# A change to a kernel

A Trainium2 kernel in raw Bass for eight cores. Each change is traced through the code before it is run; then its result is given, and at the end why.

## The inputs

From the reference program:

~~~python
kernel_name = 'mk_prb_d1_jaxref_1024_2b498a'
def setup_inputs(seed: int = 0):
    np.random.seed(seed)
    _w = jnp.asarray
    def _L0_attn_setup():
        import jax, jax.numpy as jnp
        import numpy as np
        B, S, D_IN, D_OUT = (4, 2048, 1024, 1024)
        key = jax.random.key(seed)
        ks = jax.random.split(key, 7)
        return {'X': jax.random.normal(ks[0], (B, S, D_IN), dtype=jnp.float32), 'Wq': jax.random.normal(ks[1], (D_IN, D_OUT), dtype=jnp.float32) * (1.0 / np.sqrt(D_IN)), 'bq': jax.random.normal(ks[2], (D_OUT,), dtype=jnp.float32) * 0.02, 'Wk': jax.random.normal(ks[3], (D_IN, D_OUT), dtype=jnp.float32) * (1.0 / np.sqrt(D_IN)), 'bk': jax.random.normal(ks[4], (D_OUT,), dtype=jnp.float32) * 0.02, 'Wv': jax.random.normal(ks[5], (D_IN, D_OUT), dtype=jnp.float32) * (1.0 / np.sqrt(D_IN)), 'bv': jax.random.normal(ks[6], (D_OUT,), dtype=jnp.float32) * 0.02}
    _L0_attn_in = _L0_attn_setup()
    def _L0_ffn_setup():
        import jax, jax.numpy as jnp
        import numpy as np
        EMB = 1024
        FF = 4 * EMB
        def _ternary(w):
            scale = jnp.maximum(jnp.mean(jnp.abs(w)), 1e-08)
            w_t = jnp.clip(jnp.round(w / scale), -1.0, 1.0)
            return w + jax.lax.stop_gradient(w_t - w)
        key = jax.random.key(seed)
        kx, k1, k2, kb1, kb2 = jax.random.split(key, 5)
        x = jax.random.normal(kx, (4, 2048, EMB), dtype=jnp.float32)
        lim1 = 1.0 / np.sqrt(EMB)
        lim2 = 1.0 / np.sqrt(FF)
        W1 = jax.random.uniform(k1, (FF, EMB), jnp.float32, -lim1, lim1)
        b1 = jax.random.uniform(kb1, (FF,), jnp.float32, -lim1, lim1)
        W2 = jax.random.uniform(k2, (EMB, FF), jnp.float32, -lim2, lim2)
        b2 = jax.random.uniform(kb2, (EMB,), jnp.float32, -lim2, lim2)
        return {'x': x, 'W1': W1, 'b1': b1, 'W2': W2, 'b2': b2}
    _L0_ffn_in = _L0_ffn_setup()
    _d = {
        "L0_attn_X": _L0_attn_in["X"],
        "L0_attn_Wq": _L0_attn_in["Wq"],
        "L0_attn_bq": _L0_attn_in["bq"],
        "L0_attn_Wk": _L0_attn_in["Wk"],
        "L0_attn_bk": _L0_attn_in["bk"],
        "L0_attn_Wv": _L0_attn_in["Wv"],
        "L0_attn_bv": _L0_attn_in["bv"],
        "L0_ffn_W1": _L0_ffn_in["W1"],
        "L0_ffn_b1": _L0_ffn_in["b1"],
        "L0_ffn_W2": _L0_ffn_in["W2"],
        "L0_ffn_b2": _L0_ffn_in["b2"],
    }
    _x0 = _d["L0_attn_X"]
    _d["L0_attn_X"] = jax.random.normal(jax.random.fold_in(jax.random.key(seed), 1), (16, 4096, 1024), dtype=_x0.dtype)
    del _x0
    return _d
~~~

## The kernel

This version passes the check below. Lines that stand in the diff are not repeated here, as marked.

~~~python
import numpy as np
import ml_dtypes
from contextlib import ExitStack
import concourse.bass as bass
import concourse.mybir as mybir
from concourse.bass_utils import run_bass_kernel_spmd
F32 = mybir.dt.float32
BF16 = mybir.dt.bfloat16
FP8 = mybir.dt.float8e4
AF = mybir.ActivationFunctionType
ALU = mybir.AluOpType
AX = mybir.AxisListType
D = 1024
FF = 4096
NJ = 8
NFT = 32
INV = 1.0 / 32.0
G = 8
NZ = 10
class Steps:
    def __init__(self, eng, sem):
        self.eng = eng
        self.sem = sem
        self.n = 0
    def mark(self, ins):
        ins.then_inc(self.sem, 1)
        self.n += 1
    def settle(self):
        self.eng.wait_ge(self.sem, self.n)
def build_program(nc, B, SEQ):
    NG = B * G
    NT = 4 * NG
    ROWS = B * SEQ
    assert SEQ == G * 512 and B == 2
    x_h = nc.dram_tensor("x", [ROWS, D], F32, kind="ExternalInput")
    wqt_h = nc.dram_tensor("wqt", [D, D], F32, kind="ExternalInput")
    wkt_h = nc.dram_tensor("wkt", [D, D], F32, kind="ExternalInput")
    wv_h = nc.dram_tensor("wv", [D, D], F32, kind="ExternalInput")
    w1t_h = nc.dram_tensor("w1t", [D, FF], F32, kind="ExternalInput")
    w2t_h = nc.dram_tensor("w2t", [FF, D], F32, kind="ExternalInput")
    bq_h = nc.dram_tensor("bq_l", [128, 8], F32, kind="ExternalInput")
    bk_h = nc.dram_tensor("bk_l", [128, 8], F32, kind="ExternalInput")
    b1_h = nc.dram_tensor("b1_l", [128, 32], F32, kind="ExternalInput")
    bv_h = nc.dram_tensor("bv_r", [1, D], F32, kind="ExternalInput")
    b2_h = nc.dram_tensor("b2_r", [1, D], F32, kind="ExternalInput")
    id_h = nc.dram_tensor("ident", [128, 128], BF16, kind="ExternalInput")
    tril_h = nc.dram_tensor("trilw", [128, 512], BF16, kind="ExternalInput")
    nmi_h = nc.dram_tensor("nm_init", [128, 32 * NZ], F32, kind="ExternalInput")
    zi_h = nc.dram_tensor("z_init", [128, 32 * NZ], F32, kind="ExternalInput")
    out_h = nc.dram_tensor("out", [ROWS, D], F32, kind="ExternalOutput")
    xs_h = nc.dram_tensor("xs", [G * 128, 4096], BF16, kind="Internal")
    ctx = ExitStack()
    def sb(name, shape, dt):
        return ctx.enter_context(nc.sbuf_tensor(name, shape, dt))
    def sem(name):
        return ctx.enter_context(nc.semaphore(name))
    xnt = sb("xnt", [128, G * 4096], BF16)
    w1s = sb("w1s", [128, NJ * FF], FP8)
    w2s = sb("w2s", [128, NFT * D], FP8)
    r1 = sb("r1", [128, 16384], BF16)
    r2 = sb("r2", [128, 9216], F32)
    r3 = sb("r3", [128, 2048], F32)
    b1l = sb("b1l", [128, 32], F32)
    bql = sb("bql", [128, 8], F32)
    bkl = sb("bkl", [128, 8], F32)
    bqb = sb("bqb", [128, 8], BF16)
    csb = sb("csb", [128, 8], F32)
    kap = sb("kap", [128, 1], F32)
    ident = sb("ident_sb", [128, 128], BF16)
    bst = sb("bst", [128, 4 * 12], F32)
    mv = sb("mv", [128, 4 * 2], F32)
    vpe = sb("vpe", [128, 4], F32)
    lnv = sb("lnv", [128, 4], F32)
    rstd = sb("rstd", [128, 4], F32)
    dd = sb("dd", [128, NT], F32)
    rr = sb("rr", [128, NT], F32)
    mrow = sb("mrow", [128, 32], F32)
    zrow = sb("zrow", [128, 32], F32)
    rz = sb("rz", [128, 32], F32)
    thr = sb("thr", [128, 4], F32)
    acc = sb("acc", [128, 64], F32)
    csum = sb("csum", [128, 2], F32)
    ones = sb("ones_sb", [128, 128], F32)
# ... lines 84 to 89 stand in the diff
    xld = r2[:, 0:4096]
    xnb = r2[:, 4096:6144].bitcast(BF16)
    stg = r2[:, 6144:9216]
    xo = r2[:, 0:5120]
    wv = r2[:, 5120:9216].bitcast(BF16)
    wbk = r3[:, 0:1024]
    trilw = r3[:, 1024:1280].bitcast(BF16)
    nm = r3[:, 1280:1280 + 32 * NZ]
    zc = r3[:, 1600:1600 + 32 * NZ]
    bvb = r3[:, 0:1024]
    b2b = r3[:, 1024:2048]
    ps = ctx.enter_context(nc.psum_tensor("ps", [128, 8 * 512], F32))
    def bank(b, w=512):
        return ps[:, b * 512:b * 512 + w]
# ... lines 104 to 112 stand in the diff
    d_wv = sem("d_wv")
    d_bb = sem("d_bb")
    d_xr = [sem(f"d_xr{i}") for i in range(8)]
    d_xo = [sem(f"d_xo{i}") for i in range(5)]
    d_out = [sem(f"d_out{i}") for i in range(5)]
    pe_t = sem("pe_t")
    pe_b = sem("pe_b")
    pe_a = sem("pe_a")
    pe_c = sem("pe_c")
    pe_q = sem("pe_q")
    pe_s = sem("pe_s")
    pe_r = sem("pe_r")
    pe_h = sem("pe_h")
# ... lines 126 to 131 stand in the diff
    a_q = sem("a_q")
    a_e = sem("a_e")
    a_abs = sem("a_abs")
    a_f = sem("a_f")
    a_h = sem("a_h")
    v_own = sem("v_own")
    v_bk = sem("v_bk")
    v_var = sem("v_var")
# ... lines 140 to 146 stand in the diff
    v_thr = sem("v_thr")
    v_w = sem("v_w")
    v_m = sem("v_m")
# ... lines 150 to 165 stand in the diff
            return w1t_h.ap()[j * 128:(j + 1) * 128, q * 1024:(q + 1) * 1024]
        return w2t_h.ap()[(k - 32) * 128:(k - 31) * 128, :]
    def w_dst(k):
# ... lines 169 to 200 stand in the diff
            sp.dma_start(xo[:, (k % 5) * 1024:(k % 5 + 1) * 1024], x_rows(q)).then_inc(d_xo[k % 5], 16)
        for k in range(5):
            load_xo(k)
        sp.wait_ge(v_fin, 2)
        sp.dma_start(bvb, bv_h.ap().to_broadcast([128, D])).then_inc(d_bb, 16)
        sp.dma_start(b2b, b2_h.ap().to_broadcast([128, D])).then_inc(d_bb, 16)
        for k in range(NT):
            q = 4 * order[k // 4] + k % 4
            sp.wait_ge(v_o, 2 * k + 2)
            sp.dma_start(out_h.ap()[q * 128:(q + 1) * 128, :], xo[:, (k % 5) * 1024:(k % 5 + 1) * 1024]
                         ).then_inc(d_out[k % 5], 16)
            if k % 4 == 3 and k // 4 < G:
                m = k // 4
                sp.wait_ge(pe_o, 2 * k + 2)
                sp.wait_ge(d_xs, 16 * G)
                sp.dma_start(xnt[:, m * 4096:(m + 1) * 4096], xs_h.ap()[m * 128:(m + 1) * 128, :]).then_inc(d_xr[m], 16)
            if k + 5 < NT:
                sp.wait_ge(d_out[k % 5], 16 * (k // 5 + 1))
                load_xo(k + 5)
# ... lines 220 to 243 stand in the diff
        for k in range(NT):
            gp.wait_ge(d_xo[k % 5], 16 * (k // 5 + 1))
            xt = xo[:, (k % 5) * 1024:(k % 5 + 1) * 1024]
            gp.tensor_tensor(xt, xt, b2b, ALU.add).then_inc(p_add, 1)
    def vector_prog(v):
# ... lines 249 to 258 stand in the diff
            own.settle()
            v.tensor_scalar(vpe[:], mv[:].rearrange("p (i k) -> p i k", k=2)[:, :, 1], 1e-5, None, ALU.add
                            ).then_inc(v_var, 1)
        def norm(n):
            v.wait_ge(a_rs, n + 1)
# ... lines 264 to 284 stand in the diff
                v.wait_ge(pe_t, q + 1)
                v.tensor_copy(slot[:, :, i * 128:(i + 1) * 128],
                              bank16(4 + q % 2).rearrange("p (j c) -> p j c", j=NJ)).then_inc(v_xt, 1)
        def term(n, m):
            b, g = divmod(n, G)
            c, qp = divmod(m - tb(n), 4)
            tile = 4 * g + qp
            w = 512 if c < g else (qp + 1) * 128
            src = bank(m % 4, w)
# ... lines 294 to 333 stand in the diff
            own.settle()
            own.mark(v.tensor_reduce(mrow[:], nm3, axis=AX.X, op=ALU.min))
            own.settle()
            v.tensor_tensor(nm3, nm3, mrow[:].unsqueeze(2).to_broadcast([128, 32, NZ]), ALU.subtract).then_inc(v_m, 1)
            v.wait_ge(a_f, b + 1)
            own.mark(v.tensor_tensor(zc, zc, nm, ALU.mult))
            own.settle()
            own.mark(v.tensor_reduce(zrow[:], zc3, axis=AX.X, op=ALU.add))
            own.settle()
            own.mark(v.reciprocal(rz[:], zrow[:]))
# ... lines 344 to 407 stand in the diff
        def rcol(k):
            c = 4 * order[k // 4] + k % 4
            return rr[:, c:c + 1]
        def xtile(k):
            return xo[:, (k % 5) * 1024:(k % 5 + 1) * 1024]
        def bias(k):
            v.wait_ge(p_add, k + 1)
            own.mark(v.scalar_tensor_tensor(xtile(k), bvb, rcol(k), xtile(k), ALU.mult, ALU.add))
        bias(0)
        for k in range(NT):
            v.wait_ge(pe_v, k + 1)
            own.settle()
            v.scalar_tensor_tensor(xtile(k), ps[:, 6 * 512:8 * 512], rcol(k), xtile(k), ALU.mult, ALU.add
                                   ).then_inc(v_v, 1)
            if k + 1 < NT:
                bias(k + 1)
            v.wait_ge(v_v, k + 1)
            for h in range(2):
                v.wait_ge(pe_o, 2 * k + h + 1)
                xh = xtile(k)[:, h * 512:(h + 1) * 512]
                v.tensor_tensor(xh, bank(2 * (k % 2) + h), xh, ALU.add).then_inc(v_o, 1)
    def scalar_prog(a):
        own = Steps(a, a_own)
        def rstds(n):
            a.wait_ge(v_var, n + 1)
            if n >= 1:
                a.wait_ge(v_xn, 4 * n)
            own.mark(a.activation(lnv[:], vpe[:], AF.Ln))
            own.settle()
            a.activation(rstd[:], lnv[:], AF.Exp, scale=-0.5).then_inc(a_rs, 1)
        def term(n, m):
            b, g = divmod(n, G)
            c, qp = divmod(m - tb(n), 4)
            w = 512 if c < g else (qp + 1) * 128
            col = (4 * g + qp) * NZ + (c if c < g else G)
            a.wait_ge(v_mx, m + 1)
# ... lines 444 to 495 stand in the diff
                a.wait_ge(pe_h, m + 1)
                a.activation(ht[:, f * 512:(f + 1) * 512], bank(4 + f % 2), AF.Gelu, bias=b1l[:, f:f + 1]).then_inc(a_h, 1)
    def tensor_prog(t):
        def transposes(n):
            for i in range(4):
                q = 4 * n + i
                t.wait_ge(v_xn, q + 1)
                if q >= 2:
                    t.wait_ge(v_xt, q - 1)
                for j in range(NJ):
                    k = t.transpose(bank16(4 + q % 2)[:, j * 128:(j + 1) * 128],
                                    xnb[:, i * 1024 + j * 128:i * 1024 + (j + 1) * 128], ident[:])
                k.then_inc(pe_t, 1)
        def queries(n):
            slot = (n % G) * 4096
# ... lines 511 to 516 stand in the diff
                    k = t.matmul(bank(6 + m % 2), aw[:, j * 1024 + e * 128:j * 1024 + (e + 1) * 128],
                                 xnt[:, slot + j * 512:slot + (j + 1) * 512], start=j == 0, stop=j == NJ - 1)
                k.then_inc(pe_q, 1)
        def scores(n, c):
            g = n % G
            for qp in range(4):
                m = tb(n) + 4 * c + qp
                w = 512 if c < g else (qp + 1) * 128
                if m >= 4:
                    t.wait_ge(a_e, m - 3)
                for j in range(NJ):
                    o = (n % 2) * 4096 + j * 512 + qp * 128
# ... lines 529 to 600 stand in the diff
            n = order[i]
            slot = (n % G) * 4096
            if n < G:
                t.wait_ge(d_xr[n], 16)
            for f in range(NFT):
                m = i * NFT + f
                if m >= 2:
                    t.wait_ge(a_h, m - 1)
                for j in range(NJ):
                    k = t.matmul(bank(4 + f % 2), w1s[:, j * FF + f * 128:j * FF + (f + 1) * 128],
                                 xnt[:, slot + j * 512:slot + (j + 1) * 512], start=j == 0, stop=j == NJ - 1)
                k.then_inc(pe_h, 1)
            for r in range(4):
                q = 4 * i + r
                if q == 0:
                    t.wait_ge(d_wv, 16)
                    t.wait_ge(a_e, tb(NG - 1) + 4 * G)
                else:
                    t.wait_ge(v_v, q)
                for h in range(2):
                    for j in range(NJ):
                        k = t.matmul(bank(6 + h), xnt[:, slot + j * 512 + r * 128:slot + j * 512 + (r + 1) * 128],
                                     wv[:, j * 1024 + h * 512:j * 1024 + (h + 1) * 512], start=j == 0, stop=j == NJ - 1)
                k.then_inc(pe_v, 1)
                if r == 0:
                    t.wait_ge(a_h, (i + 1) * NFT)
                for h in range(2):
                    if q >= 2:
                        t.wait_ge(v_o, 2 * (q - 2) + h + 1)
                    for f in range(NFT):
                        k = t.matmul(bank(2 * (q % 2) + h), ht[:, f * 512 + r * 128:f * 512 + (r + 1) * 128],
                                     w2s[:, f * 1024 + h * 512:f * 1024 + (h + 1) * 512], start=f == 0, stop=f == NFT - 1)
                    k.then_inc(pe_o, 1)
    blk = ctx.enter_context(nc.Block())
    blk.sync(sync_prog)
    blk.gpsimd(pool_prog)
    blk.vector(vector_prog)
    blk.scalar(scalar_prog)
    blk.tensor(tensor_prog)
    ctx.close()
    return nc
def _host_inputs(L0_attn_Wq, L0_attn_bq, L0_attn_Wk, L0_attn_bk, L0_attn_Wv, L0_attn_bv,
                 L0_ffn_W1, L0_ffn_b1, L0_ffn_W2, L0_ffn_b2):
    f32 = lambda a: np.ascontiguousarray(np.asarray(a, dtype=np.float32))
    trilw = np.ones((128, 512), dtype=ml_dtypes.bfloat16)
    trilw[:, 384:] = np.tril(np.ones((128, 128), dtype=ml_dtypes.bfloat16))
    nm_init = np.full((128, 32, NZ), 1e30, dtype=np.float32)
    z_init = np.zeros((128, 32, NZ), dtype=np.float32)
    for t in range(31):
        nm_init[:, t, NZ - 1] = 0.0
        z_init[:, t, NZ - 1] = 4096 - 128 * (t + 1)
    common = {
        "wqt": f32(np.asarray(L0_attn_Wq).T), "wkt": f32(np.asarray(L0_attn_Wk).T), "wv": f32(L0_attn_Wv),
        "w1t": f32(np.asarray(L0_ffn_W1).T), "w2t": f32(np.asarray(L0_ffn_W2).T),
        "bq_l": f32(np.asarray(L0_attn_bq).reshape(8, 128).T),
        "bk_l": f32(np.asarray(L0_attn_bk).reshape(8, 128).T),
        "b1_l": f32(np.asarray(L0_ffn_b1).reshape(32, 128).T),
        "bv_r": f32(np.asarray(L0_attn_bv).reshape(1, D)),
        "b2_r": f32(np.asarray(L0_ffn_b2).reshape(1, D)),
        "ident": np.eye(128, dtype=ml_dtypes.bfloat16),
        "trilw": trilw,
        "nm_init": nm_init.reshape(128, 32 * NZ),
        "z_init": z_init.reshape(128, 32 * NZ),
    }
    return common
def kernel(L0_attn_X, L0_attn_Wq, L0_attn_bq, L0_attn_Wk, L0_attn_bk,
           L0_attn_Wv, L0_attn_bv, L0_ffn_W1, L0_ffn_b1, L0_ffn_W2, L0_ffn_b2):
    NB, SEQ, _ = L0_attn_X.shape
    ncores = 8
    bpc = NB // ncores
    X = np.ascontiguousarray(np.asarray(L0_attn_X, dtype=np.float32)).reshape(NB * SEQ, D)
    common = _host_inputs(L0_attn_Wq, L0_attn_bq, L0_attn_Wk, L0_attn_bk, L0_attn_Wv,
                          L0_attn_bv, L0_ffn_W1, L0_ffn_b1, L0_ffn_W2, L0_ffn_b2)
    nc = bass.Bass("TRN2", target_bir_lowering=False)
    build_program(nc, bpc, SEQ)
    in_maps = []
    for c in range(ncores):
        m = dict(common)
        m["x"] = np.ascontiguousarray(X[c * bpc * SEQ:(c + 1) * bpc * SEQ, :])
        in_maps.append(m)
    res = run_bass_kernel_spmd(nc, in_maps, core_ids=list(range(ncores)))
    out = np.concatenate([np.asarray(r["out"]) for r in res.results], axis=0)
    return out.reshape(NB, SEQ, D)
~~~

## The check

Each version is built for the chip and then run in the instruction-level simulator with its race detector on. The run must end, and the outputs must be finite and agree with the reference within bounds. A version can fail by a data race, a semaphore race, a deadlock, NaN or inf, wrong values, a read of memory that it has not written, or a refusal by the build. The simulator fills memory that was never written with NaN and refuses most reads of bytes that still belong to an earlier tile.

## Change 1, to the kernel above

~~~diff
--- before.py
+++ after.py
@@ -84,6 +84,9 @@
     wq = w1s[:, 0:16384].bitcast(BF16)
     wk = w1s[:, 16384:32768].bitcast(BF16)
     bkb = w2s[:, 0:2048].bitcast(BF16)
+    wqf = xnt[:, 16384:32768].bitcast(F32)
+    wkf = [xnt[:, 8192:16384].bitcast(F32), w2s[:, 16384:32768].bitcast(F32)]
+    absb = w2s[:].bitcast(F32)
     aw = r1[:, 0:8192]
     qt = r1[:, 8192:16384]
     ht = r1
@@ -104,9 +107,12 @@
     def bank16(b):
         return ps[:, b * 512:(b + 1) * 512].bitcast(BF16)
     d_c = sem("d_c")
-    d_wq = [sem(f"d_wq{i}") for i in range(2)]
-    d_wk = [sem(f"d_wk{i}") for i in range(4)]
-    d_x = [sem(f"d_x{i}") for i in range(4)]
+    d_b = sem("d_b")
+    d_wq = [sem(f"d_wq{i}") for i in range(8)]
+    d_wk = [sem(f"d_wk{i}") for i in range(16)]
+    d_x = [sem(f"d_x{i}") for i in range(8)]
+    d_xf = [sem(f"d_xf{i}") for i in range(4)]
+    d_abs = [sem(f"d_abs{i}") for i in range(6)]
     d_stg = [sem(f"d_stg{i}") for i in range(3)]
     d_xs = sem("d_xs")
     d_ini = [sem("d_ini0"), sem("d_ini1")]
@@ -126,6 +132,8 @@
     pe_v = sem("pe_v")
     pe_o = sem("pe_o")
     a_own = sem("a_own")
+    a_wq = sem("a_wq")
+    a_dot = sem("a_dot")
     a_rs = sem("a_rs")
     a_a = sem("a_a")
     a_c = sem("a_c")
@@ -140,7 +148,8 @@
     v_xn = sem("v_xn")
     v_xt = sem("v_xt")
     v_wbk = sem("v_wbk")
-    v_dot = sem("v_dot")
+    v_wk = sem("v_wk")
+    v_kap = sem("v_kap")
     v_a = sem("v_a")
     v_mx = sem("v_mx")
     v_cs = sem("v_cs")
@@ -150,16 +159,20 @@
     v_fin = sem("v_fin")
     v_v = sem("v_v")
     v_o = sem("v_o")
+    p_wk = sem("p_wk")
+    p_dot = sem("p_dot")
     p_add = sem("p_add")
     def tb(n):
         b, g = divmod(n, G)
         return b * 4 * 36 + 2 * g * (g + 1)
-    def abs_tiles(m):
-        lo, hi = tb(1), tb(7)
-        return [k for k in range(64) if lo + k * (hi - 4 - lo) // 64 == m]
-    def tern_tiles(m):
-        lo, hi = tb(7) + 4, tb(15) + 24
-        return [k for k in range(64) if lo + k * (hi - lo) // 64 == m]
+    abs_terms = {}
+    for k in range(32):
+        abs_terms.setdefault(k * (tb(5) - 4) // 32, []).append(k)
+        abs_terms.setdefault(tb(5) + k * (tb(8) - tb(5) - 6) // 32, []).append(32 + k)
+    tern_terms = {}
+    tern_span = list(range(tb(5) + 1, tb(8) - 2)) + list(range(tb(11), tb(16) - 6))
+    for k in range(64):
+        tern_terms.setdefault(tern_span[k * len(tern_span) // 64], []).append(k)
     def w_src(k):
         if k < 32:
             j, q = divmod(k, 4)
@@ -169,32 +182,70 @@
         return w1s[:, k * 1024:(k + 1) * 1024] if k < 32 else w2s[:, (k - 32) * 1024:(k - 31) * 1024]
     def x_rows(q):
         return x_h.ap()[q * 128:(q + 1) * 128, :]
+    def x_slot(q):
+        return q % 8 if q < 24 else q % 4
+    def x_use(q):
+        return q // 8 + (x_slot(q) >= 4) if q < 24 else 2 + (q - 24) // 4 + 1
+    def x_tile(q):
+        s = x_slot(q)
+        if s == 7:
+            return absb[:, 1024:2048]
+        o = s * 1024 if s < 4 else 6144 + (s - 4) * 1024
+        return r2[:, o:o + 1024]
+    def ln_of(n):
+        g = n % G
+        if n + 3 < NG and n not in (G - 2, G - 1):
+            return [(n + 3, min(4, 4 * g + 4), min(8, 4 * g + 4))]
+        if n == G - 2:
+            return [(G + 1, 12, None)]
+        if n == G - 1:
+            return [(G + 1, None, 6), (G + 2, 20, 24)]
+        return []
+    def dots_in(n):
+        at = []
+        for m, _, kn in ln_of(n):
+            if kn is not None:
+                for i in range(4):
+                    k = kn + 4 + 2 * i
+                    if k < 4 * (n % G) + 4 and not (n == G - 1 and m == G + 2):
+                        at.append((4 * m + i, k))
+        return at
+    def dots_late(n):
+        early = [q for q, _ in dots_in(n)]
+        return [4 * m + i for m, _, kn in ln_of(n) if kn is not None for i in range(4) if 4 * m + i not in early]
+    A_REST = [(6, 0, 6), (7, 0, 7), (0, 1, 0), (1, 1, 1), (2, 1, 2), (3, 1, 3), (4, 1, 6), (5, 1, 7), (6, 1, 0), (7, 1, 1)]
     order = list(range(G, NG)) + list(range(G))
     def sync_prog(sp):
         def load_x(n):
-            for i in range(4):
-                q = 4 * n + i
-                if q >= 4:
-                    sp.wait_ge(v_dot, q - 3)
-                sp.dma_start(xld[:, i * 1024:(i + 1) * 1024], x_rows(q)).then_inc(d_x[i], 16)
-        load_x(0)
-        for dst, src in ((ident[:], id_h.ap()), (bql[:], bq_h.ap()), (bkl[:], bk_h.ap()), (b1l[:], b1_h.ap()),
-                         (trilw, tril_h.ap())):
-            sp.dma_start(dst, src).then_inc(d_c, 16)
+            for q in range(4 * n, 4 * n + 4):
+                if q >= 8:
+                    sp.wait_ge(a_dot, q - 8 + 1 if q < 28 else q - 4 + 1)
+                sp.dma_start(x_tile(q), x_rows(q)).then_inc(d_x[x_slot(q)], 16)
+        def keep(n):
+            sp.wait_ge(v_xt, 4 * n + 4)
+            sp.dma_start(xs_h.ap()[n * 128:(n + 1) * 128, :], xnt[:, n * 4096:(n + 1) * 4096]).then_inc(d_xs, 16)
+        for o in range(8):
+            sp.dma_start(wqf[:, o * 1024:(o + 1) * 1024], wqt_h.ap()[o * 128:(o + 1) * 128, :]).then_inc(d_wq[o], 16)
+        for o in range(8):
+            sp.dma_start(wkf[o // 4][:, (o % 4) * 1024 + 512:(o % 4) * 1024 + 1024],
+                         wkt_h.ap()[o * 128:(o + 1) * 128, 512:1024]).then_inc(d_wk[8 + o], 16)
         sp.dma_start(nm, nmi_h.ap()).then_inc(d_ini[0], 16)
         sp.dma_start(zc, zi_h.ap()).then_inc(d_ini[1], 16)
         load_x(1)
+        load_x(2)
+        keep(0)
+        keep(1)
+        load_x(3)
         for n in range(NG):
-            if n < G:
-                sp.wait_ge(v_xt, 4 * n + 4)
-                sp.dma_start(xs_h.ap()[n * 128:(n + 1) * 128, :], xnt[:, n * 4096:(n + 1) * 4096]).then_inc(d_xs, 16)
-            if n + 2 < NG:
-                load_x(n + 2)
+            if n + 2 < G:
+                keep(n + 2)
             if n == G - 1:
                 sp.wait_ge(v_fin, 1)
                 sp.dma_start(nm, nmi_h.ap()).then_inc(d_ini[0], 16)
                 sp.dma_start(zc, zi_h.ap()).then_inc(d_ini[1], 16)
-        sp.wait_ge(v_dot, NT)
+            if n + 4 < NG:
+                load_x(n + 4)
+        sp.wait_ge(a_dot, NT)
         sp.wait_ge(pe_t, NT)
         def load_xo(k):
             q = 4 * order[k // 4] + k % 4
@@ -220,24 +271,57 @@
         for s in range(5):
             sp.wait_ge(d_out[s], 16 * ((NT - 1 - s) // 5 + 1))
     def pool_prog(gp):
-        for i in range(2):
-            gp.dma_start(wq[:, i * 4096:(i + 1) * 4096].rearrange("p (o c) -> p o c", o=4),
-                         wqt_h.ap()[i * 512:(i + 1) * 512, :].rearrange("(o p) c -> p o c", p=128)).then_inc(d_wq[i], 16)
-        for i in range(4):
-            gp.dma_start(wk[:, i * 2048:(i + 1) * 2048].rearrange("p (o c) -> p o c", o=2),
-                         wkt_h.ap()[i * 256:(i + 1) * 256, :].rearrange("(o p) c -> p o c", p=128)).then_inc(d_wk[i], 16)
-        for k in range(128):
+        def products(n):
+            for i in range(4):
+                q = 4 * n + i
+                gp.wait_ge(v_xn, q + 1)
+                gp.tensor_tensor(x_tile(q), xnb[:, i * 1024:(i + 1) * 1024], wbk, ALU.mult).then_inc(p_dot, 1)
+        def load_abs(k):
+            if k >= 6:
+                gp.wait_ge(a_abs, k - 5)
+            s = 2 + k % 6
+            gp.dma_start(absb[:, s * 1024:(s + 1) * 1024], w_src(k)).then_inc(d_abs[k % 6], 16)
+        def load_tern(k):
             if k >= 3:
-                if k - 3 < 64:
-                    gp.wait_ge(a_abs, k - 2)
-                else:
-                    gp.wait_ge(v_w, k - 3 - 63)
-            else:
-                gp.wait_ge(d_wk[3], 16)
-            gp.dma_start(stg[:, (k % 3) * 1024:(k % 3 + 1) * 1024], w_src(k % 64)).then_inc(d_stg[k % 3], 16)
+                gp.wait_ge(v_w, k - 2)
+            gp.dma_start(stg[:, (k % 3) * 1024:(k % 3 + 1) * 1024], w_src(k)).then_inc(d_stg[k % 3], 16)
+        for dst, src in ((bql[:], bq_h.ap()), (bkl[:], bk_h.ap())):
+            gp.dma_start(dst, src).then_inc(d_b, 16)
+        for q in range(4):
+            gp.dma_start(x_tile(q), x_rows(q)).then_inc(d_xf[q], 16)
+        for dst, src in ((ident[:], id_h.ap()), (b1l[:], b1_h.ap()), (trilw, tril_h.ap())):
+            gp.dma_start(dst, src).then_inc(d_c, 16)
+        for o in range(8):
+            gp.wait_ge(d_wk[8 + o], 16)
+            gp.tensor_copy(wk[:, o * 1024 + 512:(o + 1) * 1024],
+                           wkf[o // 4][:, (o % 4) * 1024 + 512:(o % 4) * 1024 + 1024]).then_inc(p_wk, 1)
+        gp.wait_ge(p_wk, 8)
+        gp.wait_ge(v_wk, 8)
+        for k in range(6):
+            load_abs(k)
+        gp.wait_ge(v_wbk, 2)
+        products(0)
+        products(1)
+        products(2)
+        for n in range(NG):
+            if n == 5:
+                gp.wait_ge(a_dot, 24)
+                for k in range(3):
+                    load_tern(k)
+            for k in range(4 * (n % G) + 5):
+                for m, _, kn in ln_of(n):
+                    if k == kn:
+                        products(m)
+                if k < 4 * (n % G) + 4:
+                    for i in abs_terms.get(tb(n) + k, []):
+                        if i + 6 < 64:
+                            load_abs(i + 6)
+                    for i in tern_terms.get(tb(n) + k, []):
+                        if i + 3 < 64:
+                            load_tern(i + 3)
         gp.wait_ge(v_w, 64)
         gp.wait_ge(pe_t, NT)
-        gp.wait_ge(v_dot, NT)
+        gp.wait_ge(a_dot, NT)
         gp.dma_start(wv.rearrange("p (j c) -> p j c", j=NJ),
                      wv_h.ap().rearrange("(j p) c -> p j c", p=128)).then_inc(d_wv, 16)
         gp.wait_ge(d_bb, 32)
@@ -249,10 +333,13 @@
         own = Steps(v, v_own)
         def stats(n):
             for i in range(4):
-                v.wait_ge(d_x[i], 16 * (n + 1))
+                q = 4 * n + i
+                if n == 0:
+                    v.wait_ge(d_xf[i], 16)
+                else:
+                    v.wait_ge(d_x[x_slot(q)], 16 * x_use(q))
                 for h in range(2):
-                    own.mark(v.bn_stats(bst[:, i * 12 + h * 6:i * 12 + h * 6 + 6],
-                                        xld[:, i * 1024 + h * 512:i * 1024 + (h + 1) * 512]))
+                    own.mark(v.bn_stats(bst[:, i * 12 + h * 6:i * 12 + h * 6 + 6], x_tile(q)[:, h * 512:(h + 1) * 512]))
             own.settle()
             for i in range(4):
                 own.mark(v.bn_aggr(mv[:, 2 * i:2 * i + 2], bst[:, i * 12:(i + 1) * 12]))
@@ -264,21 +351,16 @@
             for i in range(4):
                 if n >= 1:
                     v.wait_ge(pe_t, 4 * (n - 1) + i + 1)
-                    v.wait_ge(v_dot, 4 * (n - 1) + i + 1)
-                v.tensor_scalar(xnb[:, i * 1024:(i + 1) * 1024], xld[:, i * 1024:(i + 1) * 1024], mv[:, 2 * i:2 * i + 1],
+                    v.wait_ge(p_dot, 4 * (n - 1) + i + 1)
+                v.tensor_scalar(xnb[:, i * 1024:(i + 1) * 1024], x_tile(4 * n + i), mv[:, 2 * i:2 * i + 1],
                                 rstd[:, i:i + 1], ALU.subtract, ALU.mult).then_inc(v_xn, 1)
-        def dots(n):
-            for i in range(4):
-                q = 4 * n + i
-                v.wait_ge(v_xn, q + 1)
-                v.scalar_tensor_tensor(xld[:, i * 1024:(i + 1) * 1024], xnb[:, i * 1024:(i + 1) * 1024], 1.0, wbk,
-                                       ALU.bypass, ALU.mult, accum_out=dd[:, q:q + 1]).then_inc(v_dot, 1)
-            v.wait_ge(v_dot, 4 * n + 4)
-            own.mark(v.tensor_scalar(dd[:, 4 * n:4 * n + 4], dd[:, 4 * n:4 * n + 4], kap[:, 0:1], None, ALU.add))
         def evac_t(n):
             g = n % G
             if n >= G:
                 v.wait_ge(d_xs, 16 * (g + 1))
+            elif n >= 2:
+                v.wait_ge(a_wq, 8)
+                v.wait_ge(p_wk, 8)
             slot = xnt[:, g * 4096:(g + 1) * 4096].rearrange("p (j c) -> p j c", j=NJ)
             for i in range(4):
                 q = 4 * n + i
@@ -294,40 +376,37 @@
             v.wait_ge(pe_s, m + 1)
             col = tile * NZ + (c if c < g else G)
             if c == g:
+                v.wait_ge(a_dot, 4 * n + qp + 1)
                 own.mark(v.scalar_tensor_tensor(src, src, dd[:, 4 * n + qp:4 * n + qp + 1], trilw[:, 512 - w:512],
                                                 ALU.add, ALU.mult))
                 own.settle()
             v.reduce_max(nm[:, col:col + 1], src, axis=AX.X, negate=True).then_inc(v_mx, 1)
         def ternary(k):
-            n = 64 + k
-            src = stg[:, (n % 3) * 1024:(n % 3 + 1) * 1024]
+            src = stg[:, (k % 3) * 1024:(k % 3 + 1) * 1024]
             w = k // 32
-            v.wait_ge(d_stg[n % 3], 16 * (n // 3 + 1))
+            v.wait_ge(d_stg[k % 3], 16 * (k // 3 + 1))
             own.mark(v.tensor_scalar(w_dst(k), src, thr[:, 2 * w + 1:2 * w + 2], None, ALU.is_lt,
                                  saturate=False))
             own.settle()
             v.scalar_tensor_tensor(w_dst(k), src, thr[:, 2 * w:2 * w + 1], w_dst(k), ALU.is_gt, ALU.subtract,
                                    saturate=False
                                    ).then_inc(v_w, 1)
-        def thresholds():
-            v.wait_ge(a_abs, 64)
-            for w in range(2):
-                v.reduce_sum(csum[:, w:w + 1], acc[:, 32 * w:32 * w + 32], axis=AX.X).then_inc(v_cs, 1)
-            v.wait_ge(pe_r, 1)
+        def thresholds(w):
+            v.wait_ge(a_abs, 32 * w + 32)
+            v.reduce_sum(csum[:, w:w + 1], acc[:, 32 * w:32 * w + 32], axis=AX.X).then_inc(v_cs, 1)
+            v.wait_ge(pe_r, w + 1)
             nw = float(FF * D)
-            for w in range(2):
-                own.mark(v.tensor_scalar(thr[:, 2 * w:2 * w + 1], bank(4)[:, w:w + 1], 0.5 / nw, 0.5e-8, ALU.mult, ALU.max))
-            own.settle()
-            for w in range(2):
-                v.tensor_scalar(thr[:, 2 * w + 1:2 * w + 2], thr[:, 2 * w:2 * w + 1], -1.0, None, ALU.mult
-                                ).then_inc(v_thr, 1)
-            v.wait_ge(v_thr, 2)
+            own.mark(v.tensor_scalar(thr[:, 2 * w:2 * w + 1], bank(4, 1), 0.5 / nw, 0.5e-8, ALU.mult, ALU.max))
+            own.settle()
+            v.tensor_scalar(thr[:, 2 * w + 1:2 * w + 2], thr[:, 2 * w:2 * w + 1], -1.0, None, ALU.mult).then_inc(v_thr, 1)
+            v.wait_ge(v_thr, w + 1)
         def final(b):
             nm3 = nm.rearrange("p (t k) -> p t k", k=NZ)
             zc3 = zc.rearrange("p (t k) -> p t k", k=NZ)
             last = tb(b * G + G - 1) + 4 * G
             v.wait_ge(v_mx, last)
             v.wait_ge(a_e, last)
+            v.wait_ge(a_dot, (b + 1) * 32)
             own.settle()
             own.mark(v.tensor_tensor(nm3[:, :, 0:G], nm3[:, :, 0:G],
                                      dd[:, b * 32:b * 32 + 32].unsqueeze(2).to_broadcast([128, 32, G]), ALU.subtract))
@@ -344,64 +423,57 @@
             own.settle()
             v.tensor_tensor(rr[:, b * 32:b * 32 + 32], zrow[:], rz[:], ALU.mult).then_inc(v_fin, 1)
         own.mark(v.memset(ones[:], 1.0))
-        stats(0)
-        v.wait_ge(d_c, 16 * 5)
+        v.wait_ge(d_b, 32)
         own.mark(v.tensor_copy(bqb[:], bql[:]))
         v.tensor_copy(bkb.rearrange("p (o m) -> p o m", o=NJ), bkl[:].unsqueeze(2).to_broadcast([128, NJ, 128])
                       ).then_inc(v_bk, 1)
+        for o in range(8):
+            v.wait_ge(d_wk[o], 16)
+            v.tensor_copy(wk[:, o * 1024:o * 1024 + 512], wkf[o // 4][:, (o % 4) * 1024:(o % 4) * 1024 + 512]
+                          ).then_inc(v_wk, 1)
+        stats(0)
+        v.wait_ge(pe_b, 2)
+        for h in range(2):
+            v.tensor_scalar(wbk[:, h * 512:(h + 1) * 512], bank(6 + h), INV, None, ALU.mult).then_inc(v_wbk, 1)
+        v.wait_ge(pe_a, 6)
+        v.tensor_scalar(aw[:, 5 * 1024:5 * 1024 + 512], bank(5), INV, None, ALU.mult).then_inc(v_a, 1)
         norm(0)
         evac_t(0)
-        v.wait_ge(pe_b, 2)
-        for h in range(2):
-            own.mark(v.tensor_scalar(wbk[:, h * 512:(h + 1) * 512], bank(6 + h), INV, None, ALU.mult))
-        own.mark(v.tensor_scalar(kap[:], bank(5, 1), INV, None, ALU.mult))
-        own.settle()
-        v.tensor_copy(mrow[:, 0:1], kap[:]).then_inc(v_wbk, 1)
-        dots(0)
         stats(1)
+        v.wait_ge(pe_c, 2)
+        v.tensor_scalar(kap[:], bank(3, 1), INV / D, None, ALU.mult).then_inc(v_kap, 1)
         norm(1)
-        for h in range(2):
-            for dt in range(1, 8, 2):
-                v.wait_ge(pe_a, 8 * h + dt + 1)
-                v.tensor_scalar(aw[:, dt * 1024 + h * 512:dt * 1024 + (h + 1) * 512], bank(dt), INV, None, ALU.mult
-                                ).then_inc(v_a, 1)
         evac_t(1)
-        dots(1)
+        stats(2)
+        norm(2)
+        v.wait_ge(d_c, 16 * 3)
         v.wait_ge(d_ini[0], 16)
         for n in range(NG):
             g = n % G
-            off = 4 * g
             if n == G:
                 v.wait_ge(d_ini[0], 32)
-            for k in range(off + 5):
-                if n != G - 1 and n + 2 < NG:
-                    if k == min(2, off):
-                        stats(n + 2)
-                    if k == min(4, off):
-                        norm(n + 2)
-                    if k == off and n != G - 2:
-                        evac_t(n + 2)
-                if n == G - 1:
-                    if k == 8:
-                        evac_t(G)
-                        dots(G)
-                        stats(G + 1)
-                    if k == 10:
-                        norm(G + 1)
-                    if k == 20:
-                        evac_t(G + 1)
-                if k == off + 4:
+            for k in range(4 * g + 5):
+                if k == 0 and n + 2 < NG and n not in (G - 2, G - 1):
+                    evac_t(n + 2)
+                if n == G - 1 and k == 4:
+                    evac_t(G)
+                if n == G - 1 and k == 16:
+                    evac_t(G + 1)
+                for m, ks, kn in ln_of(n):
+                    if k == ks:
+                        stats(m)
+                    if k == kn:
+                        norm(m)
+                if k == 4 * g + 4:
                     break
                 term(n, tb(n) + k)
-                for t in tern_tiles(tb(n) + k):
-                    ternary(t)
-            if n == G - 2:
-                thresholds()
-            elif n == G - 1:
-                dots(G + 1)
+                for i in tern_terms.get(tb(n) + k, []):
+                    ternary(i)
+            if n == 4:
+                thresholds(0)
+            if n == G - 1:
                 final(0)
-            elif n + 2 < NG:
-                dots(n + 2)
+                thresholds(1)
         final(1)
         v.wait_ge(d_bb, 32)
         v.wait_ge(v_fin, 2)
@@ -444,52 +516,70 @@
             a.activation(bank(m % 4, w), bank(m % 4, w), AF.Exp, bias=nm[:, col:col + 1], accum_out=zc[:, col:col + 1]
                          ).then_inc(a_e, 1)
         def absolute(k):
-            src = stg[:, (k % 3) * 1024:(k % 3 + 1) * 1024]
-            a.wait_ge(d_stg[k % 3], 16 * (k // 3 + 1))
+            s = 2 + k % 6
+            src = absb[:, s * 1024:(s + 1) * 1024]
+            a.wait_ge(d_abs[k % 6], 16 * (k // 6 + 1))
             a.activation(src, src, AF.Abs, accum_out=acc[:, k:k + 1]).then_inc(a_abs, 1)
-        def queries(n):
+        def dot(q):
+            a.wait_ge(p_dot, q + 1)
+            a.activation(x_tile(q), x_tile(q), AF.Identity, bias=kap[:, 0:1], accum_out=dd[:, q:q + 1]).then_inc(a_dot, 1)
+        def queries(n, late):
             for e in range(8):
                 m = 8 * n + e
                 a.wait_ge(pe_q, m + 1)
                 a.activation(qt[:, (n % 2) * 4096 + e * 512:(n % 2) * 4096 + (e + 1) * 512], bank(6 + m % 2), AF.Identity,
                              bias=csb[:, e:e + 1]).then_inc(a_q, 1)
+                for q in late[len(late) * e // 8:len(late) * (e + 1) // 8]:
+                    dot(q)
+        for o in range(8):
+            a.dma_start(wkf[o // 4][:, (o % 4) * 1024:(o % 4) * 1024 + 512], wkt_h.ap()[o * 128:(o + 1) * 128, 0:512]
+                        ).then_inc(d_wk[o], 16)
+        for o in range(8):
+            a.wait_ge(d_wq[o], 16)
+            a.activation(wq[:, o * 1024:(o + 1) * 1024], wqf[:, o * 1024:(o + 1) * 1024], AF.Copy).then_inc(a_wq, 1)
         rstds(0)
+        for i in range(5):
+            a.wait_ge(pe_a, i + 1)
+            a.activation(aw[:, i * 1024:i * 1024 + 512], bank(i), AF.Copy, scale=INV).then_inc(a_a, 1)
+        for i in range(10):
+            dt, h, b = A_REST[i]
+            a.wait_ge(pe_a, 6 + i + 1)
+            a.activation(aw[:, dt * 1024 + h * 512:dt * 1024 + (h + 1) * 512], bank(b), AF.Copy, scale=INV
+                         ).then_inc(a_a, 1)
+        a.wait_ge(pe_c, 1)
+        a.activation(csb[:], bank(2, 8), AF.Copy, scale=INV).then_inc(a_c, 1)
         rstds(1)
-        for h in range(2):
-            for dt in range(0, 8, 2):
-                a.wait_ge(pe_a, 8 * h + dt + 1)
-                a.activation(aw[:, dt * 1024 + h * 512:dt * 1024 + (h + 1) * 512], bank(dt), AF.Copy, scale=INV
-                             ).then_inc(a_a, 1)
-        a.wait_ge(pe_c, 1)
-        a.activation(csb[:], bank(0, 8), AF.Copy, scale=INV).then_inc(a_c, 1)
         a.wait_ge(a_c, 1)
-        queries(0)
-        queries(1)
+        a.wait_ge(v_kap, 1)
+        queries(0, [0, 1, 2, 3])
+        rstds(2)
+        queries(1, [4, 5, 6, 7])
         a.wait_ge(d_ini[1], 16)
         for n in range(NG):
             g = n % G
-            off = 4 * g
             if n == G:
                 a.wait_ge(d_ini[1], 32)
-            for k in range(off + 5):
-                if n != G - 1 and n + 2 < NG and k == min(2, off):
-                    rstds(n + 2)
-                if n == G - 1 and k == 8:
-                    rstds(G + 1)
-                if k == off + 4:
+            for k in range(4 * g + 5):
+                for m, ks, _ in ln_of(n):
+                    if k == ks:
+                        rstds(m)
+                if k == 4 * g + 4:
                     break
                 term(n, tb(n) + k)
-                for t in abs_tiles(tb(n) + k):
-                    absolute(t)
-            if n == G - 1:
-                queries(G)
-                queries(G + 1)
-            elif n != G - 2 and n + 2 < NG:
-                queries(n + 2)
+                for i in abs_terms.get(tb(n) + k, []):
+                    absolute(i)
+                for q, kd in dots_in(n):
+                    if kd == k:
+                        dot(q)
             if g == G - 1:
                 b = n // G
                 a.wait_ge(v_m, b + 1)
                 a.activation(nm, nm, AF.Exp, scale=-1.0).then_inc(a_f, 1)
+            if n == G - 1:
+                queries(G, dots_late(n))
+                queries(G + 1, [])
+            elif n != G - 2 and n + 2 < NG:
+                queries(n + 2, ([8, 9, 10, 11] if n == 0 else []) + dots_late(n))
         for i in range(NG):
             for f in range(NFT):
                 m = i * NFT + f
@@ -511,6 +601,12 @@
             t.wait_ge(v_xt, 4 * n + 4)
             for e in range(8):
                 m = 8 * n + e
+                if e == 4 and n == 0:
+                    transposes(1)
+                if e == 4 and n in (6, G):
+                    w = 0 if n == 6 else 1
+                    t.wait_ge(v_cs, w + 1)
+                    t.matmul(bank(4, 1), ones[:], csum[:, w:w + 1], start=True, stop=True).then_inc(pe_r, 1)
                 if m >= 2:
                     t.wait_ge(a_q, m - 1)
                 for j in range(NJ):
@@ -529,72 +625,71 @@
                     k = t.matmul(bank(m % 4, w), qt[:, o:o + 128], xnt[:, c * 4096 + j * 512:c * 4096 + j * 512 + w],
                                  start=j == 0, stop=j == NJ - 1)
                 k.then_inc(pe_s, 1)
-        t.wait_ge(d_c, 16 * 5)
-        transposes(0)
         t.wait_ge(v_bk, 1)
-        t.wait_ge(v_xt, 4)
-        for i in range(2):
-            t.wait_ge(d_wq[i], 16)
-        for h in range(2):
-            for o in range(NJ):
+        for o in range(NJ):
+            t.wait_ge(a_wq, o + 1)
+            t.wait_ge(v_wk, o + 1)
+            for h in range(2):
                 k = t.matmul(bank(6 + h), bkb[:, o * 128:(o + 1) * 128], wq[:, o * 1024 + h * 512:o * 1024 + (h + 1) * 512],
                              start=o == 0, stop=o == NJ - 1)
-        k.then_inc(pe_b, 1)
-        for o in range(NJ):
-            k = t.matmul(bank(5, 1), bkb[:, o * 128:(o + 1) * 128], bqb[:, o:o + 1], start=o == 0, stop=o == NJ - 1)
-        k.then_inc(pe_b, 1)
-        for o in range(NJ):
-            if o % 2 == 0:
-                t.wait_ge(d_wk[o // 2], 16)
-            for dt in range(8):
-                if o == 0 and dt == 5:
-                    t.wait_ge(v_wbk, 1)
+                if o == NJ - 1:
+                    k.then_inc(pe_b, 1)
+            for dt in range(6):
                 k = t.matmul(bank(dt), wq[:, o * 1024 + dt * 128:o * 1024 + (dt + 1) * 128], wk[:, o * 1024:o * 1024 + 512],
                              start=o == 0, stop=o == NJ - 1)
                 if o == NJ - 1:
                     k.then_inc(pe_a, 1)
-        for dt in range(8):
-            if dt % 2 == 0:
-                t.wait_ge(a_a, dt // 2 + 1)
+        t.wait_ge(p_wk, 8)
+        for i in range(10):
+            dt, h, b = A_REST[i]
+            if i < 2:
+                t.wait_ge(v_wbk, i + 1)
+            elif i < 6:
+                t.wait_ge(a_a, i - 1)
             else:
-                t.wait_ge(v_a, dt // 2 + 1)
+                t.wait_ge(a_a, 5 + i - 6 + 1)
             for o in range(NJ):
-                k = t.matmul(bank(dt), wq[:, o * 1024 + dt * 128:o * 1024 + (dt + 1) * 128],
-                             wk[:, o * 1024 + 512:o * 1024 + 1024], start=o == 0, stop=o == NJ - 1)
+                k = t.matmul(bank(b), wq[:, o * 1024 + dt * 128:o * 1024 + (dt + 1) * 128],
+                             wk[:, o * 1024 + h * 512:o * 1024 + (h + 1) * 512], start=o == 0, stop=o == NJ - 1)
             k.then_inc(pe_a, 1)
-        t.wait_ge(a_a, 5)
+            if i == 7:
+                t.wait_ge(d_c, 16 * 3)
+                t.wait_ge(v_a, 1)
+                t.wait_ge(a_a, 5)
+                transposes(0)
+        t.wait_ge(a_a, 5 + 5 + 1)
         for e in range(8):
             for o in range(NJ):
-                k = t.matmul(bank(0)[:, e:e + 1], wk[:, o * 1024 + e * 128:o * 1024 + (e + 1) * 128], bqb[:, o:o + 1],
+                k = t.matmul(bank(2)[:, e:e + 1], wk[:, o * 1024 + e * 128:o * 1024 + (e + 1) * 128], bqb[:, o:o + 1],
                              start=o == 0, stop=o == NJ - 1)
         k.then_inc(pe_c, 1)
-        t.wait_ge(a_a, 8)
-        t.wait_ge(v_a, 8)
-        transposes(1)
+        for o in range(NJ):
+            k = t.matmul(bank(3, 1), bkb[:, o * 128:(o + 1) * 128], bqb[:, o:o + 1], start=o == 0, stop=o == NJ - 1)
+        k.then_inc(pe_c, 1)
+        t.wait_ge(a_a, 15)
         queries(0)
         queries(1)
         t.wait_ge(a_c, 1)
+        t.wait_ge(v_kap, 1)
         for n in range(NG):
             g = n % G
-            t.wait_ge(a_q, 8 * n + 8)
             for c in range(g + 1):
+                if c == 0 and n + 2 < NG and n not in (G - 2, G - 1):
+                    if n + 2 >= 7:
+                        t.wait_ge(v_thr, 1 if n < G else 2)
+                    transposes(n + 2)
                 if n == G - 1:
-                    if c == 2:
+                    if c == 1:
                         transposes(G)
-                    if c == 5:
+                    if c == 4:
                         transposes(G + 1)
-                elif n != G - 2 and n + 2 < NG and c == g:
-                    transposes(n + 2)
+                if c == 0:
+                    t.wait_ge(a_q, 8 * n + 8)
                 scores(n, c)
-            if n == G - 2:
-                t.wait_ge(v_cs, 2)
-                t.wait_ge(v_xt, 4 * G)
-                t.matmul(bank(4)[:, 0:2], ones[:], csum[:, 0:2], start=True, stop=True).then_inc(pe_r, 1)
-                t.wait_ge(v_thr, 2)
-            elif n == G - 1:
+            if n == G - 1:
                 queries(G)
                 queries(G + 1)
-            elif n + 2 < NG:
+            elif n != G - 2 and n + 2 < NG:
                 queries(n + 2)
         t.wait_ge(v_w, 64)
         for i in range(NG):
~~~

### Trace

1. Inventory, in diff order.
 - Views: `wqf` (xnt slots 4-7), `wkf` (xnt slots 2-3, and w2s bytes 16384-32767), `absb` (all of w2s).
 - Semaphores: `d_b`, `d_wq`, `d_wk`, `d_x`, `d_xf`, `d_abs`, `a_wq`, `a_dot`, `v_wk`, `v_kap`, `p_wk`, `p_dot`; `v_dot` goes.
 - Schedules: `abs_terms`, `tern_terms`, `x_slot`, `x_use`, `ln_of`, `dots_in`, `dots_late`, `A_REST`.
 - Sync: f32 weight loads, x loads, `keep`.
 - Pool: half of the wk casts, products, abs and ternary loads.
 - Vector: stats by slot, other half of wk, no dots, split `thresholds(w)`, earlier evac.
 - Scalar: wq cast, aw evacuations, `dot`.
 - Tensor: setup matmuls reordered over banks 0-7, `pe_r` inside `queries`, transposes at c==0.

2. Overlaid bytes in w2s. bkb is 0-2047, x slot 7 is 4096-8191, abs slots 2-7 are 8192-32767, `wkf[1]` is 16384-32767. Could an abs load land on unread wkf? Pool runs `gp.wait_ge(p_wk, 8)` and `gp.wait_ge(v_wk, 8)` before `load_abs(0)`, so both reading engines are finished.

3. xnt overlays. `evac_t(0)` and `evac_t(1)` write columns 0-8191, below `wkf[0]` at 8192. From n=2, `a_wq` 8 and `p_wk` 8 are waited for, and Vector's own copies are earlier in its FIFO, already awaited by Tensor through `v_wk` ahead of the `pe_t` that the evac needs. Closed.

4. x slots. Slots 4-6 are r2 6144-9215, which is `stg`. The last users are q=20..22, and Pool waits `a_dot` 24 at n==5 before `load_tern(0)`; q>=24 uses q%4. Reuse: q=8 waits `a_dot` 1 (q=0), q=24 waits 17 (q=16), q=28 waits 25 (q=24), q=36 waits 33 (q=32). `x_use`: slot 0 carries q=8,16,24,28,32,36, giving 1,2,3,4,5,6; slot 4 carries q=4,12,20, giving 1,2,3. q=0..3 sit on `d_xf`. Counts agree.

5. Setup banks. First pass: banks 6,7 for wbk, 0-5 for dt 0-5. `A_REST` 0,1 reuse 6,7 after `v_wbk` 1,2; i=2..5 reuse 0..3 after `a_a` 1..4; i=6,7 need banks 6,7 evacuated, which are `a_a` 6,7, the value of `5 + i - 6 + 1`; i=8,9 need `a_a` 8,9, banks 0,1. The transposes after i==7 use banks 4,5 and wait `a_a` 5 and `v_a` 1. csb in bank 2 and kap in bank 3 follow `a_a` 11, which covers i=4 and 5. All 16 aw pieces exist: five, one on Vector, ten. Open groups are in separate banks, which the Trainium skill's PSUM page allows, since `first_mm` clears only its own bank.

6. Start-up cycle? Scalar's `rstds(0)` needs `stats(0)`, which needs `d_b`, `d_xf` and earlier bias and wk copies. Vector's `norm(0)` then feeds `transposes(0)`. `stats(1)` needs q=4..7, loaded without a wait. kap needs `pe_c` 2, before `queries(0)`. Vector's `norm(1)` needs `p_dot` 1..4 (Pool `products(0)`). `transposes(1)` runs at e==4; dots 0..3 follow e=1,3,5,7; `load_x(2)` waits on those, `stats(2)` on the load, `rstds(2)` on the stats. No edge returns.

7. Dot order, since `a_dot` is a count. queries(0): 0-3; queries(1): 4-7; end of n=0: 8-11 then 12-15; n=1: 16-19; n=2: 20-23; n=3: 24 at k=12, 25 at k=14, late 26,27; n=4: 28-31 at k=12..18; n=5: 32-35; n=7: 36-39 at k=10..16, late 40-43. Order is by q throughout. Each follows its `products`, which Pool issues before the loop over n for dots 0-11 and at the earlier `kn` for the rest. Each diagonal term waits `a_dot`, 4n+qp+1.

8. Batch boundary. At n=6, k=12, `stats(9)` needs q=36..39, whose loads wait `a_dot` 33..36, done at n=5. At n=7, k=4, `evac_t(8)` matches `transposes(G)` at c==1, after scores(7,0) has read slot 0. k=6 norm(9) needs `pe_t` 36, available. k=16 matches c==4, after slot 1's last score at c=1. k=20 `stats(10)` needs `a_dot` 37..40, finished at k=16. `final(0)` and Scalar exchange `v_m` and `a_f` before Scalar enters `queries(G)`, so `thresholds(1)` is reached.

9. `pe_r` in bank 4. For n==6, `v_xt` 28 shows every transpose evacuated. For n==G the wait is only `v_xt` 36, while `transposes(9)` also used bank 4 (q=38). Is that copy ordered before the matmul? Tensor's own transposes waits stop at `v_xt` 38, one short. The matmul does wait `v_cs` 2, raised by a reduce at the end of n=7, many Vector instructions and settles after the k=16 copy. The skill's tensor-engine page gives VectorE a strict FIFO, and its Vector page says the next op does not start until the pipe empties. The copy is read out before that increment. Afterwards `transposes(10)` waits `v_thr` 2, and `transposes(7)` waits `v_thr` 1.

10. Abs and ternary timing. Abs 0..31 end at term 54, before `thresholds(0)` after n=4; 32..63 end at term 135, inside n=7. tern_span has 81 + 114 = 195 entries; k=26 gives term 140, k=27 gives 169, k=32 gives 184, k=63 gives 278. So w=1 pieces come after `thresholds(1)`, when abs slots and x slot 7 are finished (`a_abs` 64, `a_dot` 32). Pool's `load_abs(i+6)` and `load_tern(i+3)` wait on work at the same term, while the products needed for that term were issued at a smaller or equal k. No cycle.

11. Values and operands. The product is summed with `kap` as bias over 1024 columns; kap holds INV/D times the dot, so 1024 biases restore the former addend. Pool operands are all SBUF. Removed `d_c` of 5 becomes 3 plus `d_b` 2, each waited in full before its Vector and Tensor readers. The tail waits replace `v_dot` by `a_dot` NT, covering xnb and x tiles before xo and wv overwrite them. `d_xs` keeps its increments, one per `keep`, and its `16 * (g + 1)` waits.

12. Weighing: no fault was reached. The riskiest new access is the second `pe_r` matmul into bank 4 without a direct `v_xt` 40 wait; `t.wait_ge(v_cs, w + 1)` closes it through Vector's order. The forecast is a pass, with residual doubt on that indirect ordering and on the omitted lines.

Verdict before the run: it passes the check (chance of passing: 77 in 100).

### Result

The version passed the check. It also gave the right result on a Trainium2 chip.

## Why change 1 passed

A near version failed with a data race:

~~~text
PsumBankConflict: PSUM bank conflict (core 0): Activation READ(ps) and the earlier PE WRITE(ps) both use PSUM bank 2, partitions 0-31, and nothing orders them: the earlier instruction is PE instruction #248 and engine Activation is only synchronized with PE instructions through #240.
Prior Instruction I-5957 :  PE Matmult out=[dt.float32@ps_set+1032:[[4096, 128], [1, 1]]] in=[dt.bfloat16@bqb_set+7:[[8, 128], [1, 1]], dt.bfloat16@w2s_set+896:[[16384, 128], [1, 128]]] start_tensor_calc=False stop_tensor_calc=True tile_size=(128, 128) tile_position=(0, 0)  update:S[pe_c]++1
[cut]
~~~

From that version to this one (the hunks that bear on the fault; 10 others are left out):

~~~diff
--- before.py
+++ after.py
@@ -437,5 +442,5 @@
         stats(1)
         v.wait_ge(pe_c, 2)
-        v.tensor_scalar(kap[:], bank(2)[:, 8:9], INV / D, None, ALU.mult).then_inc(v_kap, 1)
+        v.tensor_scalar(kap[:], bank(3, 1), INV / D, None, ALU.mult).then_inc(v_kap, 1)
         norm(1)
         evac_t(1)
@@ -653,5 +658,5 @@
                 t.wait_ge(a_a, 5)
                 transposes(0)
-        t.wait_ge(a_a, 5 + 4 + 1)
+        t.wait_ge(a_a, 5 + 5 + 1)
         for e in range(8):
             for o in range(NJ):
@@ -660,5 +665,5 @@
         k.then_inc(pe_c, 1)
         for o in range(NJ):
-            k = t.matmul(bank(2)[:, 8:9], bkb[:, o * 128:(o + 1) * 128], bqb[:, o:o + 1], start=o == 0, stop=o == NJ - 1)
+            k = t.matmul(bank(3, 1), bkb[:, o * 128:(o + 1) * 128], bqb[:, o:o + 1], start=o == 0, stop=o == NJ - 1)
         k.then_inc(pe_c, 1)
         t.wait_ge(a_a, 15)
~~~

It holds because the two small results that follow the `aw` matmuls lie in different PSUM banks. Tensor writes csb with `bank(2)[:, e:e + 1]` and raises `pe_c` to 1; Scalar then reads `bank(2, 8)`. Tensor goes straight on to the eight kap matmuls, with no wait on that read. They write `bank(3, 1)`, and `t.wait_ge(a_a, 5 + 5 + 1)`, value 11, covers the last earlier reader of bank 3, the evacuation of `A_REST[5]`.

The near version wrote kap to `bank(2)[:, 8:9]`. Its message names element 1032, which is 2*512+8, with `bqb_set+7` and a `pe_c` update: the last kap matmul, PE #248. Activation was synchronized only through #240, eight matmuls earlier, which fits the `pe_c` 1 wait. The printed Tensor code gives the same count: 64 first-pass matmuls, 80 for `A_REST`, 32 transposes and 64 for csb make 240, so #240 is the matmul that raises `pe_c` to 1. Scalar's later reads of bank 2 come after `pe_q` waits that lie past #248, so the Activation READ is csb's read of columns 0-7. Different columns do not help: the message and the Trainium skill's PSUM page both judge two engines by bank and 32-partition quadrant. The near wait of 10 covered bank 2 only (`A_REST[4]`); moving kap needed 11. The older kernel had csb in bank 0 and kap in bank 5. The near version on a chip: not run.

The trace in hindsight. The forecast was right. Step 5 decided it: "csb in bank 2 and kap in bank 3 follow `a_a` 11, which covers i=4 and 5" recounts correctly. It never named Scalar's csb read running beside the kap matmuls, which is the risk the near version exposed.

Step 12 instead called the second `pe_r` matmul the riskiest.

Step 9 is false in "the next op does not start until the pipe empties": the Vector page adds that a next op which is not held starts earlier. Vector's strict FIFO, the step's other support, stands. The simulator pass and the right chip result found no failure there.

The counts in steps 2-4, 7, 8 and 10 recount correctly. Step 12's doubt over omitted lines is settled for this run.

To carry over. When small matmul results are packed into one PSUM bank, check whether another engine reads the first while Tensor still writes the next, since disjoint columns of one bank and quadrant still conflict. When a result moves to another bank, recount the wait for that bank's last reader.
